# Prologue and weight-staging rework: six landing buffers, the high-half weight split moved to GpSimd, a layer-dependent lag in the normalisation pipeline, and a smaller matmul group

A Trainium2 kernel in raw Bass, reviewed for correctness before it was run.

## The reference

~~~python
import numpy as np
import jax
import jax.numpy as jnp
def _softmax(x, axis=-1):
    return jax.nn.softmax(x, axis=axis)
def _gelu(x):
    return jax.nn.gelu(x, approximate=True)
def _silu(x):
    return jax.nn.silu(x)
def _sigmoid(x):
    return jax.nn.sigmoid(x)
def _layernorm(x, axis=-1, eps=1e-5):
    m = jnp.mean(x, axis=axis, keepdims=True)
    v = jnp.var(x, axis=axis, keepdims=True)
    return (x - m) / jnp.sqrt(v + eps)
def _scatter_add(tgt, idx, src, axis=0):
    return tgt.at[idx].add(src)
def _segment_sum(src, seg, n):
    return jax.ops.segment_sum(src, seg, n)
kernel_name = 'mk_conv_preact_d4_conv_nhwc1024_ceb4d6'
def setup_inputs(seed: int = 0):
    np.random.seed(seed)
    _w = jnp.asarray
    def _rec_inputs():
        import jax
        import jax.numpy as jnp
        _gk = jax.random.key(seed)
        x = 7.22e-05 + 1 * jax.random.normal(jax.random.fold_in(_gk, 1), (64, 16, 8, 1024), jnp.float32)
        return x
    x = _rec_inputs()
    def _L0_conv_setup():
        import jax, jax.numpy as jnp
        import numpy as np
        B, C, N, D = (64, 16, 8, 1024)
        key = jax.random.key(seed)
        k1, k2, k3 = jax.random.split(key, 3)
        coeffs = jax.random.normal(k1, (B, C, N, D), dtype=jnp.float32)
        bound = 1.0 / np.sqrt(D)
        W = jax.random.uniform(k2, (D, D), dtype=jnp.float32, minval=-bound, maxval=bound)
        b = jax.random.uniform(k3, (D,), dtype=jnp.float32, minval=-bound, maxval=bound)
        threshold = jnp.float32(0.1)
        return {'coeffs': coeffs, 'W': W, 'b': b, 'threshold': threshold}
    _L0_conv_all = _L0_conv_setup()
    _L0_conv_in = {k: v for k, v in _L0_conv_all.items() if k in ('W', 'b', 'threshold', )}
    del _L0_conv_all
    def _L1_conv_setup():
        import jax, jax.numpy as jnp
        import numpy as np
        B, C, N, D = (64, 16, 8, 1024)
        key = jax.random.key(seed)
        k1, k2, k3 = jax.random.split(key, 3)
        coeffs = jax.random.normal(k1, (B, C, N, D), dtype=jnp.float32)
        bound = 1.0 / np.sqrt(D)
        W = jax.random.uniform(k2, (D, D), dtype=jnp.float32, minval=-bound, maxval=bound)
        b = jax.random.uniform(k3, (D,), dtype=jnp.float32, minval=-bound, maxval=bound)
        threshold = jnp.float32(0.1)
        return {'coeffs': coeffs, 'W': W, 'b': b, 'threshold': threshold}
    _L1_conv_all = _L1_conv_setup()
    _L1_conv_in = {k: v for k, v in _L1_conv_all.items() if k in ('W', 'b', 'threshold', )}
    del _L1_conv_all
    def _L2_conv_setup():
        import jax, jax.numpy as jnp
        import numpy as np
        B, C, N, D = (64, 16, 8, 1024)
        key = jax.random.key(seed)
        k1, k2, k3 = jax.random.split(key, 3)
        coeffs = jax.random.normal(k1, (B, C, N, D), dtype=jnp.float32)
        bound = 1.0 / np.sqrt(D)
        W = jax.random.uniform(k2, (D, D), dtype=jnp.float32, minval=-bound, maxval=bound)
        b = jax.random.uniform(k3, (D,), dtype=jnp.float32, minval=-bound, maxval=bound)
        threshold = jnp.float32(0.1)
        return {'coeffs': coeffs, 'W': W, 'b': b, 'threshold': threshold}
    _L2_conv_all = _L2_conv_setup()
    _L2_conv_in = {k: v for k, v in _L2_conv_all.items() if k in ('W', 'b', 'threshold', )}
    del _L2_conv_all
    def _L3_conv_setup():
        import jax, jax.numpy as jnp
        import numpy as np
        B, C, N, D = (64, 16, 8, 1024)
        key = jax.random.key(seed)
        k1, k2, k3 = jax.random.split(key, 3)
        coeffs = jax.random.normal(k1, (B, C, N, D), dtype=jnp.float32)
        bound = 1.0 / np.sqrt(D)
        W = jax.random.uniform(k2, (D, D), dtype=jnp.float32, minval=-bound, maxval=bound)
        b = jax.random.uniform(k3, (D,), dtype=jnp.float32, minval=-bound, maxval=bound)
        threshold = jnp.float32(0.1)
        return {'coeffs': coeffs, 'W': W, 'b': b, 'threshold': threshold}
    _L3_conv_all = _L3_conv_setup()
    _L3_conv_in = {k: v for k, v in _L3_conv_all.items() if k in ('W', 'b', 'threshold', )}
    del _L3_conv_all
    return {
        "x": x,
        "L0_conv_W": _L0_conv_in["W"],
        "L0_conv_b": _L0_conv_in["b"],
        "L0_conv_threshold": _L0_conv_in["threshold"],
        "L1_conv_W": _L1_conv_in["W"],
        "L1_conv_b": _L1_conv_in["b"],
        "L1_conv_threshold": _L1_conv_in["threshold"],
        "L2_conv_W": _L2_conv_in["W"],
        "L2_conv_b": _L2_conv_in["b"],
        "L2_conv_threshold": _L2_conv_in["threshold"],
        "L3_conv_W": _L3_conv_in["W"],
        "L3_conv_b": _L3_conv_in["b"],
        "L3_conv_threshold": _L3_conv_in["threshold"],
    }
def reference(x, L0_conv_W, L0_conv_b, L0_conv_threshold, L1_conv_W, L1_conv_b, L1_conv_threshold, L2_conv_W, L2_conv_b, L2_conv_threshold, L3_conv_W, L3_conv_b, L3_conv_threshold):
    import jax
    import jax.numpy as jnp
    def _L0_conv_ref(coeffs, W, b, threshold):
        import jax, jax.numpy as jnp
        import numpy as np
        B, C, N, D = (64, 16, 8, 1024)
        gate = jax.nn.sigmoid(jnp.einsum('bcnd,ed->bcne', coeffs, W) + b)
        gated = coeffs * gate
        return jnp.where(jnp.abs(gated) < threshold, jnp.float32(0.0), gated)
    def _L1_conv_ref(coeffs, W, b, threshold):
        import jax, jax.numpy as jnp
        import numpy as np
        B, C, N, D = (64, 16, 8, 1024)
        gate = jax.nn.sigmoid(jnp.einsum('bcnd,ed->bcne', coeffs, W) + b)
        gated = coeffs * gate
        return jnp.where(jnp.abs(gated) < threshold, jnp.float32(0.0), gated)
    def _L2_conv_ref(coeffs, W, b, threshold):
        import jax, jax.numpy as jnp
        import numpy as np
        B, C, N, D = (64, 16, 8, 1024)
        gate = jax.nn.sigmoid(jnp.einsum('bcnd,ed->bcne', coeffs, W) + b)
        gated = coeffs * gate
        return jnp.where(jnp.abs(gated) < threshold, jnp.float32(0.0), gated)
    def _L3_conv_ref(coeffs, W, b, threshold):
        import jax, jax.numpy as jnp
        import numpy as np
        B, C, N, D = (64, 16, 8, 1024)
        gate = jax.nn.sigmoid(jnp.einsum('bcnd,ed->bcne', coeffs, W) + b)
        gated = coeffs * gate
        return jnp.where(jnp.abs(gated) < threshold, jnp.float32(0.0), gated)
    def _gn(v, G=32, eps=1e-5):
        B_, H_, W_, C_ = v.shape
        g = v.reshape(B_, H_, W_, G, C_ // G)
        m = jnp.mean(g, axis=(1, 2, 4), keepdims=True)
        s = jnp.var(g, axis=(1, 2, 4), keepdims=True)
        return ((g - m) / jnp.sqrt(s + eps)).reshape(v.shape)
    def _ln_c(v, eps=1e-6):
        m = jnp.mean(v, axis=-1, keepdims=True)
        s = jnp.var(v, axis=-1, keepdims=True)
        return (v - m) / jnp.sqrt(s + eps)
    def _ln_t(v, eps=1e-5):
        m = jnp.mean(v, axis=-1, keepdims=True)
        s = jnp.var(v, axis=-1, keepdims=True)
        return (v - m) / jnp.sqrt(s + eps)
    def _to_tokens(v):
        B_, H_, W_, C_ = v.shape
        return v.reshape(B_, H_ * W_, C_)
    def _from_tokens(t, like):
        return t.reshape(like.shape)
    x = x + _L0_conv_ref(_gn(x), L0_conv_W, L0_conv_b, L0_conv_threshold)
    x = x + _L1_conv_ref(_gn(x), L1_conv_W, L1_conv_b, L1_conv_threshold)
    x = x + _L2_conv_ref(_gn(x), L2_conv_W, L2_conv_b, L2_conv_threshold)
    x = x + _L3_conv_ref(_gn(x), L3_conv_W, L3_conv_b, L3_conv_threshold)
    return x
_drawn_inputs = setup_inputs
def setup_inputs(seed=0):
    import zlib
    import numpy as np
    out = dict(_drawn_inputs(seed))
    spreads = {}
    factors = {'L0_conv_b': 8.0, 'L1_conv_b': 26.46, 'L2_conv_b': 33.386, 'L3_conv_b': 40.787}
    for name, (base, spread) in spreads.items():
        noise = np.random.default_rng([zlib.crc32(name.encode()), seed]).standard_normal(out[name].shape)
        drawn = base * np.exp(spread * noise) if base else spread * noise
        out[name] = jnp.asarray(drawn.astype(out[name].dtype))
    for name, factor in factors.items():
        out[name] = (out[name] * factor).astype(out[name].dtype)
    return out
~~~

## The kernel before

This version passed the check below.

~~~python
from contextlib import ExitStack
import concourse.bass as bass
from concourse import mybir
P = 128
F32 = mybir.dt.float32
F16 = mybir.dt.float16
U32 = mybir.dt.uint32
ALU = mybir.AluOpType
ACT = mybir.ActivationFunctionType
LAYERS = 4
SAMPLES = 4
N_IN_SAMPLE = 128
ROWS = SAMPLES * N_IN_SAMPLE
EPS = 1e-5
X_SCALE = 256.0
W_SUM_LIMIT = 16384.0
W_SUM_FLOOR = 1e-30
GROUP = 5
TURN = 32
def build(nc, x_dram, w_dram, b_dram, thr_dram, out_dram):
    blocks, chunks = x_dram.shape[0], x_dram.shape[1]
    tiles = chunks
    steps_per_block = LAYERS * tiles
    piece = chunks * P
    with ExitStack() as ctx:
        def sb(name, shape, dt):
            return ctx.enter_context(nc.sbuf_tensor(name, shape, dt))
        def sem(name):
            return ctx.enter_context(nc.semaphore(name))
        w_hi = sb("w_hi", [P, LAYERS, tiles, piece], F16)
        w_lo = sb("w_lo", [P, LAYERS, tiles, piece], F16)
        resid = sb("resid", [P, chunks, ROWS], F32)
        normed = sb("normed", [P, chunks, ROWS], F32)
        n_hi = sb("n_hi", [P, 2, chunks, ROWS], F16)
        n_lo = sb("n_lo", [P, 2, chunks, ROWS], F16)
        gated = sb("gated", [P, 2, ROWS], F32)
        stage = sb("stage", [P, 4, ROWS], F32)
        stats = sb("stats", [P, 3, TURN], F32)
        stats_turned = sb("stats_turned", [P, 3, TURN], F32)
        group_stats = sb("group_stats", [P, 2, 2], F32)
        coef_turned = sb("coef_turned", [P, 2, 2], F32)
        coef = sb("coef", [P, 2, 2, TURN], F32)
        minus_half = sb("minus_half", [P, 1], F32)
        eps = sb("eps", [P, 1], F32)
        bias = sb("bias", [P, LAYERS, tiles], F32)
        threshold = sb("threshold", [P, LAYERS], F32)
        w_sum = sb("w_sum", [P, LAYERS, tiles], F32)
        w_max = sb("w_max", [P, LAYERS, tiles], F32)
        w_inv = sb("w_inv", [P, LAYERS, tiles], F32)
        w_scale = sb("w_scale", [P, LAYERS, tiles], F32)
        w_unscale = sb("w_unscale", [P, LAYERS, tiles], F32)
        z_scale = sb("z_scale", [P, LAYERS, tiles], F32)
        banks = ctx.enter_context(nc.psum_tensor("banks", [P, tiles, ROWS], F32))
        products = sem("products")
        gates = sem("gates")
        gated_ready = sem("gated_ready")
        magnitudes = sem("magnitudes")
        kept = sem("kept")
        summed = sem("summed")
        stats_ready = sem("stats_ready")
        turned = sem("turned")
        aggregated = sem("aggregated")
        inv_std = sem("inv_std")
        coef_ready = sem("coef_ready")
        spread = sem("spread")
        normed_ready = sem("normed_ready")
        hi_ready = sem("hi_ready")
        lo_ready = sem("lo_ready")
        var_eps = sem("var_eps")
        x_loaded = [sem(f"x_loaded{k}") for k in range(chunks)]
        stored = [sem(f"stored{j}") for j in range(4)]
        w_loaded = [sem(f"w_loaded{j}") for j in range(2)]
        w_summed = sem("w_summed")
        w_max_ready = sem("w_max_ready")
        w_limited = sem("w_limited")
        w_inverted = sem("w_inverted")
        w_scaled = sem("w_scaled")
        w_hi_ready = sem("w_hi_ready")
        w_ready = sem("w_ready")
        w_unscaled = sem("w_unscaled")
        z_scales = sem("z_scales")
        constants = sem("constants")
        params = sem("params")
        def stage_piece(q):
            return stage[:, 2 * (q % 2):2 * (q % 2) + 2, :].rearrange("p a n -> p (a n)")
        def of_sample(ap, s):
            return ap.rearrange("p (h r q) -> p h r q", h=2, q=2)[:, s // 2, :, s % 2]
        def first_tile(blk, layer):
            return blk * steps_per_block + layer * tiles
        block = ctx.enter_context(nc.Block())
        @block.sync
        def _(sp):
            def load_x(blk, k):
                sp.dma_start(resid[:, k, :], x_dram[blk, k]).then_inc(x_loaded[k], 16)
            def load_w(q):
                if q >= 2:
                    sp.wait_ge(w_ready, q - 1)
                sp.dma_start(stage_piece(q), w_dram[q // tiles, q % tiles]).then_inc(w_loaded[q % 2], 16)
            def turn_over(blk, more):
                for k in range(chunks):
                    sp.wait_ge(summed, first_tile(blk, LAYERS - 1) + k + 1)
                    if more:
                        load_x(blk + 1, k)
                    sp.dma_start(out_dram[blk, k], stage[:, k % 4, :]).then_inc(stored[k % 4], 16)
            load_w(0)
            load_w(1)
            load_x(0, 0)
            load_x(0, 1)
            sp.dma_start(bias[:], b_dram).then_inc(params, 16)
            sp.dma_start(threshold[:], thr_dram).then_inc(params, 16)
            for k in range(2, chunks):
                load_x(0, k)
            for q in range(2, LAYERS * tiles):
                load_w(q)
            turn_over(0, True)
            with sp.Fori(1, blocks - 1) as blk:
                turn_over(blk, True)
            turn_over(blocks - 1, False)
            for j in range(4):
                sp.wait_ge(stored[j], 16 * blocks * chunks // 4)
        @block.tensor
        def _(pe):
            def wait_w(layer, e, first):
                if first:
                    pe.wait_ge(w_ready, layer * tiles + e + 1)
            def add_chunk(layer, e, k):
                for w, n in ((w_hi, n_hi), (w_hi, n_lo), (w_lo, n_hi)):
                    last = nc.tensor.matmul(
                        banks[:, e, :], w[:, layer, e, k * P:(k + 1) * P], n[:, layer % 2, k, :],
                        start=(k == 0 and w is w_hi and n is n_hi), stop=(k == chunks - 1 and w is w_lo))
                if k == chunks - 1:
                    last.then_inc(products, 1)
            def layer_products(blk, layer, first):
                base = first_tile(blk, layer)
                for k in range(chunks):
                    pe.wait_ge(lo_ready, base + k + 1)
                    for e in range(GROUP):
                        if k == 0:
                            wait_w(layer, e, first)
                            if not (first and layer == 0):
                                pe.wait_ge(kept, base - tiles + e + 1)
                        add_chunk(layer, e, k)
                for e in range(GROUP, tiles):
                    wait_w(layer, e, first)
                    if not (first and layer == 0):
                        pe.wait_ge(kept, base - tiles + e + 1)
                    for k in range(chunks):
                        add_chunk(layer, e, k)
            for layer in range(LAYERS):
                layer_products(0, layer, True)
            with pe.Fori(1, blocks) as blk:
                for layer in range(LAYERS):
                    layer_products(blk, layer, False)
        @block.scalar
        def _(act):
            def sum_piece(q):
                layer, e = divmod(q, tiles)
                act.wait_ge(w_loaded[q % 2], 16 * (q // 2 + 1))
                nc.scalar.activation(w_hi[:, layer, e, :], stage_piece(q), ACT.Abs,
                                     accum_out=w_sum[:, layer, e:e + 1]).then_inc(w_summed, 1)
            def split_piece(q):
                layer, e = divmod(q, tiles)
                act.wait_ge(w_scaled, q + 1)
                nc.scalar.activation(w_hi[:, layer, e, :], stage_piece(q), ACT.Copy,
                                     scale=w_scale[:, layer, e:e + 1]).then_inc(w_hi_ready, 1)
            def gate(blk, layer, e):
                t = first_tile(blk, layer) + e
                act.wait_ge(products, t + 1)
                nc.scalar.activation(banks[:, e, :], banks[:, e, :], ACT.Sigmoid,
                                     bias=bias[:, layer, e:e + 1],
                                     scale=z_scale[:, layer, e:e + 1]).then_inc(gates, 1)
            def magnitude(blk, layer, e):
                t = first_tile(blk, layer) + e
                act.wait_ge(gated_ready, t + 1)
                nc.scalar.activation(banks[:, e, :], gated[:, e % 2, :], ACT.Abs).then_inc(magnitudes, 1)
            def normalise(n, k):
                act.wait_ge(spread, n + 1)
                for s in range(SAMPLES):
                    last = nc.scalar.activation(
                        of_sample(normed[:, k, :], s), of_sample(resid[:, k, :], s), ACT.Identity,
                        scale=coef[:, k % 2, 0, s:s + 1], bias=coef[:, k % 2, 1, s:s + 1])
                last.then_inc(normed_ready, 1)
            def high_part(n, k, half):
                act.wait_ge(normed_ready, n + 1)
                nc.scalar.activation(n_hi[:, half, k, :], normed[:, k, :], ACT.Copy,
                                     scale=X_SCALE).then_inc(hi_ready, 1)
            def finish(blk, layer, first=False, more=True):
                last_layer = layer == LAYERS - 1
                to_norm = first_tile(blk, layer) + tiles
                if first:
                    act.wait_ge(z_scales, layer + 1)
                for s in range(tiles + 2):
                    if s < tiles:
                        gate(blk, layer, s)
                    if s >= 2 and more:
                        normalise(to_norm + s - 2, s - 2)
                    if s < tiles:
                        magnitude(blk, layer, s)
                    if s >= 2 and more:
                        high_part(to_norm + s - 2, s - 2, (layer + 1) % 2)
                    if first and not last_layer:
                        if s < tiles:
                            sum_piece((layer + 1) * tiles + s)
                        if 1 <= s <= tiles:
                            split_piece((layer + 1) * tiles + s - 1)
            act.wait_ge(params, 32)
            for k in range(chunks):
                sum_piece(k)
                normalise(k, k)
                high_part(k, k, 0)
                split_piece(k)
            for layer in range(LAYERS):
                finish(0, layer, first=True)
            with act.Fori(1, blocks - 1) as blk:
                for layer in range(LAYERS):
                    finish(blk, layer)
            for layer in range(LAYERS):
                finish(blocks - 1, layer, more=layer < LAYERS - 1)
        @block.vector
        def _(dve):
            def gating(blk, layer, e):
                t = first_tile(blk, layer) + e
                dve.wait_ge(gates, t + 1)
                nc.vector.tensor_tensor(gated[:, e % 2, :], normed[:, e, :], banks[:, e, :],
                                        ALU.mult).then_inc(gated_ready, 1)
            def keep(blk, layer, e):
                t = first_tile(blk, layer) + e
                dve.wait_ge(magnitudes, t + 1)
                nc.vector.scalar_tensor_tensor(
                    out=gated[:, e % 2, :], in0=banks[:, e, :], scalar=threshold[:, layer:layer + 1],
                    in1=gated[:, e % 2, :], op0=ALU.is_ge, op1=ALU.mult).then_inc(kept, 1)
            def statistics(n, k):
                for h in range(2):
                    half = resid[:, k, h * 2 * N_IN_SAMPLE:(h + 1) * 2 * N_IN_SAMPLE]
                    last = nc.vector.bn_stats(
                        stats[:, :, 2 * h:2 * h + 2].rearrange("p v s -> p s v"), half)
                last.then_inc(stats_ready, 1)
                dve.wait_ge(stats_ready, n + 1)
                nc.vector.transpose(stats_turned[:].rearrange("p v c -> p (v c)"),
                                    stats[:].rearrange("p v c -> p (v c)")).then_inc(turned, 1)
                dve.wait_ge(constants, 3)
                dve.wait_ge(turned, n + 1)
                nc.vector.bn_aggr(group_stats[:, k % 2, :],
                                  stats_turned[:].rearrange("p v c -> p c v")).then_inc(aggregated, 1)
            def spread_coef(n, k):
                dve.wait_ge(coef_ready, n + 1)
                nc.vector.transpose(coef[:, k % 2, :, :],
                                    coef_turned[:, k % 2, :].unsqueeze(2).to_broadcast([P, 2, TURN]))\
                    .then_inc(spread, 1)
            def low_part(n, k, half):
                dve.wait_ge(hi_ready, n + 1)
                nc.vector.scalar_tensor_tensor(
                    out=n_lo[:, half, k, :], in0=normed[:, k, :], scalar=X_SCALE,
                    in1=n_hi[:, half, k, :], op0=ALU.mult, op1=ALU.subtract).then_inc(lo_ready, 1)
            def scale_piece(q):
                layer, e = divmod(q, tiles)
                col = slice(e, e + 1)
                dve.wait_ge(w_limited, q + 1)
                nc.vector.reciprocal(w_inv[:, layer, col], w_max[:, layer, col]).then_inc(w_inverted, 1)
                dve.wait_ge(w_inverted, q + 1)
                nc.vector.tensor_scalar(w_scale[:, layer, col].bitcast(U32), w_inv[:, layer, col].bitcast(U32),
                                        0x7F800000, None, ALU.bitwise_and).then_inc(w_scaled, 1)
            def low_piece(q):
                layer, e = divmod(q, tiles)
                dve.wait_ge(w_hi_ready, q + 1)
                nc.vector.scalar_tensor_tensor(
                    out=w_lo[:, layer, e, :], in0=stage_piece(q), scalar=w_scale[:, layer, e:e + 1],
                    in1=w_hi[:, layer, e, :], op0=ALU.mult, op1=ALU.subtract).then_inc(w_ready, 1)
            def layer_scales(layer):
                nc.vector.reciprocal(w_unscale[:, layer, :], w_scale[:, layer, :]).then_inc(w_unscaled, 1)
                dve.wait_ge(w_unscaled, layer + 1)
                nc.vector.tensor_scalar(z_scale[:, layer, :], w_unscale[:, layer, :], 1.0 / X_SCALE, None,
                                        ALU.mult).then_inc(z_scales, 1)
            def finish(blk, layer, first=False, more=True):
                last_layer = layer == LAYERS - 1
                to_norm = first_tile(blk, layer) + tiles
                for s in range(tiles + 2):
                    if s >= 2 and more:
                        spread_coef(to_norm + s - 2, s - 2)
                    if 2 <= s < tiles and not more:
                        dve.wait_ge(summed, first_tile(blk, layer) + s - 1)
                    if s < tiles:
                        gating(blk, layer, s)
                    if 1 <= s <= tiles and more:
                        if last_layer:
                            dve.wait_ge(x_loaded[s - 1], 16 * (blk + 2))
                        else:
                            dve.wait_ge(summed, first_tile(blk, layer) + s)
                        statistics(to_norm + s - 1, s - 1)
                    if s < tiles:
                        keep(blk, layer, s)
                    if s >= 2 and more:
                        low_part(to_norm + s - 2, s - 2, (layer + 1) % 2)
                    if first and not last_layer:
                        if s < tiles:
                            scale_piece((layer + 1) * tiles + s)
                        if 1 <= s <= tiles:
                            low_piece((layer + 1) * tiles + s - 1)
                        if s == tiles:
                            layer_scales(layer + 1)
            nc.vector.memset(minus_half[:], -0.5).then_inc(constants, 1)
            nc.vector.memset(eps[:], EPS).then_inc(constants, 1)
            nc.vector.memset(stats[:], 1.0).then_inc(constants, 1)
            dve.wait_ge(constants, 3)
            dve.wait_ge(params, 32)
            for k in range(chunks + 1):
                if k < chunks:
                    dve.wait_ge(x_loaded[k], 16)
                    statistics(k, k)
                    scale_piece(k)
                    spread_coef(k, k)
                    low_part(k, k, 0)
                    low_piece(k)
            layer_scales(0)
            for layer in range(LAYERS):
                finish(0, layer, first=True)
            with dve.Fori(1, blocks - 1) as blk:
                for layer in range(LAYERS):
                    finish(blk, layer)
            for layer in range(LAYERS):
                finish(blocks - 1, layer, more=layer < LAYERS - 1)
        @block.gpsimd
        def _(pool):
            def coefficients(n, k):
                ring = k % 2
                mean, var = group_stats[:, ring, 0:1], group_stats[:, ring, 1:2]
                std_inv, shift = coef_turned[:, ring, 0:1], coef_turned[:, ring, 1:2]
                pool.wait_ge(aggregated, n + 1)
                nc.gpsimd.tensor_tensor(var, var, eps[:], ALU.add).then_inc(var_eps, 1)
                pool.wait_ge(var_eps, n + 1)
                nc.gpsimd.tensor_tensor(std_inv, var, minus_half[:], ALU.pow).then_inc(inv_std, 1)
                pool.wait_ge(constants, 3)
                pool.wait_ge(inv_std, n + 1)
                nc.gpsimd.tensor_scalar(shift, mean, std_inv, -1.0, ALU.mult, ALU.mult).then_inc(coef_ready, 1)
            def add(blk, layer, e, first):
                t = first_tile(blk, layer) + e
                pool.wait_ge(kept, t + 1)
                if layer < LAYERS - 1:
                    out = resid[:, e, :]
                else:
                    out = stage[:, e % 4, :]
                    if not first:
                        pool.wait_ge(stored[e % 4], 32 * blk + 16 * (e // 4))
                    elif e >= 4:
                        pool.wait_ge(stored[e % 4], 16)
                nc.gpsimd.tensor_tensor(out, resid[:, e, :], gated[:, e % 2, :], ALU.add).then_inc(summed, 1)
            def limit_piece(q):
                layer, e = divmod(q, tiles)
                col = slice(e, e + 1)
                pool.wait_ge(w_summed, q + 1)
                nc.gpsimd.partition_all_reduce(w_max[:, layer, col], w_sum[:, layer, col], P,
                                               bass.bass_isa.ReduceOp.max).then_inc(w_max_ready, 1)
                pool.wait_ge(w_max_ready, q + 1)
                nc.gpsimd.tensor_scalar(w_max[:, layer, col], w_max[:, layer, col], 1.0 / W_SUM_LIMIT,
                                        W_SUM_FLOOR, ALU.mult, ALU.max).then_inc(w_limited, 1)
            def finish(blk, layer, first=False, more=True):
                to_norm = first_tile(blk, layer) + tiles
                for s in range(tiles + 1):
                    if s >= 1 and more:
                        if s < tiles:
                            coefficients(to_norm + s - 1, s - 1)
                    if s < tiles:
                        add(blk, layer, s, first)
                    if s == tiles and more:
                        coefficients(to_norm + s - 1, s - 1)
                    if first and layer < LAYERS - 1 and s < tiles:
                        limit_piece((layer + 1) * tiles + s)
            pool.wait_ge(constants, 3)
            for k in range(chunks):
                limit_piece(k)
                coefficients(k, k)
            for layer in range(LAYERS):
                finish(0, layer, first=True)
            with pool.Fori(1, blocks - 1) as blk:
                for layer in range(LAYERS):
                    finish(blk, layer)
            for layer in range(LAYERS):
                finish(blocks - 1, layer, more=layer < LAYERS - 1)
def kernel(**inputs):
    import numpy as np
    import concourse.bacc as bacc
    from concourse.bass_utils import run_bass_kernel_spmd
    x = np.asarray(inputs["x"])
    d = x.shape[-1]
    chunks, blocks = d // P, x.shape[0] // SAMPLES
    xt = x.reshape(blocks, 2, 2, N_IN_SAMPLE, chunks, P).transpose(0, 4, 5, 1, 3, 2)
    w = [np.asarray(inputs[f"L{i}_conv_W"]).reshape(chunks, P, chunks, P).transpose(0, 3, 2, 1)
         for i in range(LAYERS)]
    b = [np.asarray(inputs[f"L{i}_conv_b"]).reshape(chunks, P).T for i in range(LAYERS)]
    thr = [np.broadcast_to(np.asarray(inputs[f"L{i}_conv_threshold"]).reshape(1, 1), (P, 1))
           for i in range(LAYERS)]
    arrays = {
        "x_t": np.ascontiguousarray(xt).reshape(blocks, chunks, P, ROWS),
        "w_t": np.ascontiguousarray(np.stack(w)).reshape(LAYERS, chunks, P, chunks * P),
        "b_t": np.ascontiguousarray(np.stack(b, axis=1)),
        "thr_t": np.ascontiguousarray(np.concatenate(thr, axis=1)),
    }
    nc = bacc.Bacc("TRN2", target_bir_lowering=False, num_devices=1)
    args = [nc.dram_tensor(name, a.shape, mybir.dt.from_np(a.dtype), kind="ExternalInput").ap()
            for name, a in arrays.items()]
    out = nc.dram_tensor("out_t", (blocks, chunks, P, ROWS), F32, kind="ExternalOutput").ap()
    build(nc, *args, out)
    r = run_bass_kernel_spmd(nc, [arrays], core_ids=[0])
    got = r.results[0]["out_t"].reshape(blocks, chunks, P, 2, N_IN_SAMPLE, 2)
    return np.ascontiguousarray(got.transpose(0, 3, 5, 4, 1, 2)).reshape(x.shape)
~~~

## The change

The change shortens the start-up phase by letting the first layer's weight pieces land in six buffers instead of two. Four of these are fp32 views of the second halves of `n_hi` and `n_lo`, which layer 0 does not yet need. The fp16 high-part split of the weights moves from ScalarE to GpSimd, and x and W loads are interleaved. In the last layer, statistics of the next block trail by one more step, so that the reload of `resid` can hide behind other work. `GROUP` drops to 3 so that fewer output tiles wait on the incoming chunks.

~~~diff
--- before.py
+++ after.py
@@ -14,9 +14,9 @@
 EPS = 1e-5
 X_SCALE = 256.0
 W_SUM_LIMIT = 16384.0
 W_SUM_FLOOR = 1e-30
-GROUP = 5
+GROUP = 3
 TURN = 32
 def build(nc, x_dram, w_dram, b_dram, thr_dram, out_dram):
     blocks, chunks = x_dram.shape[0], x_dram.shape[1]
     tiles = chunks
@@ -68,9 +68,9 @@
         lo_ready = sem("lo_ready")
         var_eps = sem("var_eps")
         x_loaded = [sem(f"x_loaded{k}") for k in range(chunks)]
         stored = [sem(f"stored{j}") for j in range(4)]
-        w_loaded = [sem(f"w_loaded{j}") for j in range(2)]
+        w_loaded = [sem(f"w_loaded{j}") for j in range(6)]
         w_summed = sem("w_summed")
         w_max_ready = sem("w_max_ready")
         w_limited = sem("w_limited")
         w_inverted = sem("w_inverted")
@@ -80,10 +80,21 @@
         w_unscaled = sem("w_unscaled")
         z_scales = sem("z_scales")
         constants = sem("constants")
         params = sem("params")
+        spare = [half[:, 1, 4 * j:4 * j + 4, :].rearrange("p a n -> p (a n)").bitcast(F32)
+                 for half in (n_hi, n_lo) for j in range(2)]
+        landings = [stage[:, 2 * j:2 * j + 2, :].rearrange("p a n -> p (a n)") for j in range(2)] + spare
+        def landing(q):
+            return q % len(landings) if q < tiles else q % 2
+        def before(q):
+            return max((r for r in range(q) if landing(r) == landing(q)), default=None)
+        def loads_until(q):
+            return 16 * sum(landing(r) == landing(q) for r in range(q + 1))
         def stage_piece(q):
-            return stage[:, 2 * (q % 2):2 * (q % 2) + 2, :].rearrange("p a n -> p (a n)")
+            return landings[landing(q)]
+        def lag(layer):
+            return 2 if layer == LAYERS - 1 else 1
         def of_sample(ap, s):
             return ap.rearrange("p (h r q) -> p h r q", h=2, q=2)[:, s // 2, :, s % 2]
         def first_tile(blk, layer):
             return blk * steps_per_block + layer * tiles
@@ -92,26 +103,24 @@
         def _(sp):
             def load_x(blk, k):
                 sp.dma_start(resid[:, k, :], x_dram[blk, k]).then_inc(x_loaded[k], 16)
             def load_w(q):
-                if q >= 2:
-                    sp.wait_ge(w_ready, q - 1)
-                sp.dma_start(stage_piece(q), w_dram[q // tiles, q % tiles]).then_inc(w_loaded[q % 2], 16)
+                if before(q) is not None:
+                    sp.wait_ge(w_ready, before(q) + 1)
+                sp.dma_start(stage_piece(q), w_dram[q // tiles, q % tiles]).then_inc(w_loaded[landing(q)], 16)
             def turn_over(blk, more):
                 for k in range(chunks):
                     sp.wait_ge(summed, first_tile(blk, LAYERS - 1) + k + 1)
                     if more:
                         load_x(blk + 1, k)
                     sp.dma_start(out_dram[blk, k], stage[:, k % 4, :]).then_inc(stored[k % 4], 16)
-            load_w(0)
-            load_w(1)
-            load_x(0, 0)
-            load_x(0, 1)
-            sp.dma_start(bias[:], b_dram).then_inc(params, 16)
-            sp.dma_start(threshold[:], thr_dram).then_inc(params, 16)
-            for k in range(2, chunks):
+            for k in range(chunks):
                 load_x(0, k)
-            for q in range(2, LAYERS * tiles):
+                load_w(k)
+                if k == GROUP:
+                    sp.dma_start(bias[:], b_dram).then_inc(params, 16)
+                    sp.dma_start(threshold[:], thr_dram).then_inc(params, 16)
+            for q in range(tiles, LAYERS * tiles):
                 load_w(q)
             turn_over(0, True)
             with sp.Fori(1, blocks - 1) as blk:
                 turn_over(blk, True)
@@ -154,16 +163,11 @@
         @block.scalar
         def _(act):
             def sum_piece(q):
                 layer, e = divmod(q, tiles)
-                act.wait_ge(w_loaded[q % 2], 16 * (q // 2 + 1))
+                act.wait_ge(w_loaded[landing(q)], loads_until(q))
                 nc.scalar.activation(w_hi[:, layer, e, :], stage_piece(q), ACT.Abs,
                                      accum_out=w_sum[:, layer, e:e + 1]).then_inc(w_summed, 1)
-            def split_piece(q):
-                layer, e = divmod(q, tiles)
-                act.wait_ge(w_scaled, q + 1)
-                nc.scalar.activation(w_hi[:, layer, e, :], stage_piece(q), ACT.Copy,
-                                     scale=w_scale[:, layer, e:e + 1]).then_inc(w_hi_ready, 1)
             def gate(blk, layer, e):
                 t = first_tile(blk, layer) + e
                 act.wait_ge(products, t + 1)
                 nc.scalar.activation(banks[:, e, :], banks[:, e, :], ACT.Sigmoid,
@@ -188,28 +192,25 @@
                 last_layer = layer == LAYERS - 1
                 to_norm = first_tile(blk, layer) + tiles
                 if first:
                     act.wait_ge(z_scales, layer + 1)
-                for s in range(tiles + 2):
+                for s in range(tiles + lag(layer) + 1):
+                    k = s - lag(layer) - 1
                     if s < tiles:
                         gate(blk, layer, s)
-                    if s >= 2 and more:
-                        normalise(to_norm + s - 2, s - 2)
+                    if k >= 0 and more:
+                        normalise(to_norm + k, k)
                     if s < tiles:
                         magnitude(blk, layer, s)
-                    if s >= 2 and more:
-                        high_part(to_norm + s - 2, s - 2, (layer + 1) % 2)
-                    if first and not last_layer:
-                        if s < tiles:
-                            sum_piece((layer + 1) * tiles + s)
-                        if 1 <= s <= tiles:
-                            split_piece((layer + 1) * tiles + s - 1)
-            act.wait_ge(params, 32)
+                    if k >= 0 and more:
+                        high_part(to_norm + k, k, (layer + 1) % 2)
+                    if first and not last_layer and s < tiles:
+                        sum_piece((layer + 1) * tiles + s)
             for k in range(chunks):
                 sum_piece(k)
                 normalise(k, k)
                 high_part(k, k, 0)
-                split_piece(k)
+            act.wait_ge(params, 32)
             for layer in range(LAYERS):
                 finish(0, layer, first=True)
             with act.Fori(1, blocks - 1) as blk:
                 for layer in range(LAYERS):
@@ -273,46 +274,49 @@
                                         ALU.mult).then_inc(z_scales, 1)
             def finish(blk, layer, first=False, more=True):
                 last_layer = layer == LAYERS - 1
                 to_norm = first_tile(blk, layer) + tiles
-                for s in range(tiles + 2):
-                    if s >= 2 and more:
-                        spread_coef(to_norm + s - 2, s - 2)
-                    if 2 <= s < tiles and not more:
+                piece0 = (layer + 1) * tiles
+                for s in range(tiles + lag(layer) + 1):
+                    c, k = s - lag(layer), s - lag(layer) - 1
+                    if first and not last_layer and 1 <= s <= tiles:
+                        scale_piece(piece0 + s - 1)
+                    if k >= 0 and more:
+                        spread_coef(to_norm + k, k)
+                    if 2 <= s < tiles and last_layer:
                         dve.wait_ge(summed, first_tile(blk, layer) + s - 1)
                     if s < tiles:
                         gating(blk, layer, s)
-                    if 1 <= s <= tiles and more:
+                    if 0 <= c < tiles and more:
                         if last_layer:
-                            dve.wait_ge(x_loaded[s - 1], 16 * (blk + 2))
+                            dve.wait_ge(x_loaded[c], 16 * (blk + 2))
                         else:
-                            dve.wait_ge(summed, first_tile(blk, layer) + s)
-                        statistics(to_norm + s - 1, s - 1)
+                            dve.wait_ge(summed, first_tile(blk, layer) + c + 1)
+                        statistics(to_norm + c, c)
                     if s < tiles:
                         keep(blk, layer, s)
-                    if s >= 2 and more:
-                        low_part(to_norm + s - 2, s - 2, (layer + 1) % 2)
-                    if first and not last_layer:
-                        if s < tiles:
-                            scale_piece((layer + 1) * tiles + s)
-                        if 1 <= s <= tiles:
-                            low_piece((layer + 1) * tiles + s - 1)
+                    if k >= 0 and more:
+                        low_part(to_norm + k, k, (layer + 1) % 2)
+                    if first and not last_layer and 1 <= s <= tiles:
+                        low_piece(piece0 + s - 1)
                         if s == tiles:
                             layer_scales(layer + 1)
             nc.vector.memset(minus_half[:], -0.5).then_inc(constants, 1)
             nc.vector.memset(eps[:], EPS).then_inc(constants, 1)
             nc.vector.memset(stats[:], 1.0).then_inc(constants, 1)
             dve.wait_ge(constants, 3)
-            dve.wait_ge(params, 32)
             for k in range(chunks + 1):
                 if k < chunks:
                     dve.wait_ge(x_loaded[k], 16)
                     statistics(k, k)
+                if k > 0:
+                    low_part(k - 1, k - 1, 0)
+                    low_piece(k - 1)
+                if k < chunks:
                     scale_piece(k)
                     spread_coef(k, k)
-                    low_part(k, k, 0)
-                    low_piece(k)
             layer_scales(0)
+            dve.wait_ge(params, 32)
             for layer in range(LAYERS):
                 finish(0, layer, first=True)
             with dve.Fori(1, blocks - 1) as blk:
                 for layer in range(LAYERS):
@@ -352,24 +356,31 @@
                                                bass.bass_isa.ReduceOp.max).then_inc(w_max_ready, 1)
                 pool.wait_ge(w_max_ready, q + 1)
                 nc.gpsimd.tensor_scalar(w_max[:, layer, col], w_max[:, layer, col], 1.0 / W_SUM_LIMIT,
                                         W_SUM_FLOOR, ALU.mult, ALU.max).then_inc(w_limited, 1)
+            def split_piece(q):
+                layer, e = divmod(q, tiles)
+                pool.wait_ge(w_scaled, q + 1)
+                nc.gpsimd.tensor_scalar(w_hi[:, layer, e, :], stage_piece(q), w_scale[:, layer, e:e + 1], 1.0,
+                                        ALU.mult, ALU.mult).then_inc(w_hi_ready, 1)
             def finish(blk, layer, first=False, more=True):
                 to_norm = first_tile(blk, layer) + tiles
-                for s in range(tiles + 1):
-                    if s >= 1 and more:
-                        if s < tiles:
-                            coefficients(to_norm + s - 1, s - 1)
+                piece0 = (layer + 1) * tiles
+                for s in range(tiles + lag(layer)):
+                    c = s - lag(layer)
+                    if first and layer < LAYERS - 1 and s >= 1:
+                        split_piece(piece0 + s - 1)
+                    if c >= 0 and more:
+                        coefficients(to_norm + c, c)
                     if s < tiles:
                         add(blk, layer, s, first)
-                    if s == tiles and more:
-                        coefficients(to_norm + s - 1, s - 1)
                     if first and layer < LAYERS - 1 and s < tiles:
-                        limit_piece((layer + 1) * tiles + s)
+                        limit_piece(piece0 + s)
             pool.wait_ge(constants, 3)
             for k in range(chunks):
+                coefficients(k, k)
                 limit_piece(k)
-                coefficients(k, k)
+                split_piece(k)
             for layer in range(LAYERS):
                 finish(0, layer, first=True)
             with pool.Fori(1, blocks - 1) as blk:
                 for layer in range(LAYERS):
~~~

## The check

The check is the build for the chip, then a run in the instruction-level simulator with its race detector on. The run must end, and the outputs must be finite and agree with the reference within bounds. The ways it can end:

A. it passes
B. a data race: two accesses to the same memory (SBUF, PSUM or DRAM) that nothing orders, a PSUM bank conflict among them
C. a semaphore race: a wait that different increments can meet, or an increment or clear that is not ordered with a wait and can change what the wait sees
D. deadlock or hang: instructions wait on each other for ever, whether the build finds the cycle, the simulator stops, or the run times out
E. NaN or inf turns up in an output or on the way
F. wrong values: finite, but they differ from the reference by more than the check allows
G. a read of memory that was never written or still holds another tile's data, or an access out of bounds
H. the build refuses the kernel: no space, an operand or instruction that the hardware rules do not allow, or a check of the builder such as low-precision accumulation
I. the chip stops the program with an error

## The review, before the run

The least trusted place is the reuse of `n_hi[:, 1]` and `n_lo[:, 1]` as fp32 landings.

**Landing views.** Each spare is 4 × 512 fp16 = 4096 bytes, which is 1024 fp32 and equals `piece`. The merged dimension is contiguous and the start is 4-byte aligned. The one build risk is a `bitcast` that changes element size. The old code only bitcast fp32 to U32.

**Landing counts.** Pieces 0..5 use slots 0..5, 6 and 7 use slots 0 and 1, and later pieces use `q % 2`.
- `before(6)=0`, `before(7)=1`, `before(8)=6`, `before(10)=8`.
- `loads_until` gives 16, 32, 48 for q = 0, 6, 8, matching SP's issue order.
- SP waits `w_ready >= before(q)+1`. That increment follows `low_piece`, which waits for Pool's split, hence for `w_scaled`, `w_limited`, `w_summed` and `w_loaded`. All three readers are done, and no two loads on one semaphore overlap.

**Spare slots against activations.** Layer 0's matmuls read half 0 only.
- The first overwrite of half 1 is `high_part(8, 0, 1)` at ACT step s=2, after `gate(0, 0, 2)`. That gate needs `products >= 3`, and PE had waited `w_ready >= 3`, so piece 2 is finished.
- Chunks 4..7 hold piece 3 and are written from s=6, later still.
- `n_lo[:, 1]` holds pieces 4 and 5. Its writer is DVE, after its own `low_piece`, which already waited for Pool.

**`w_hi`.** ACT writes the throwaway Abs, then Pool overwrites it after `w_scaled >= q+1`, which follows `w_summed`. DVE reads after `w_hi_ready`, and PE reads after `w_ready`. The Pool `tensor_scalar` has the same operand form as the existing `shift` instruction. The scale is a power of two, so the split value is unchanged, and `low_piece` subtracts whatever rounding occurred.

**Prologue deadlock.** For chunk k, Pool runs coefficients, limit, split. DVE runs statistics(k), low parts of k-1, scale(k), spread(k). ACT runs sum, normalise, high part.
- Low parts of k-1 need only split and high part of k-1, which need scale and spread of k-1.
- `load_x(0, 7)` sits behind SP's wait for `w_ready >= 1`, reached in DVE trip k=1.
- No cycle exists. The params are issued at k=3, before any SP wait.

**First-block finish.** At step s, DVE's `scale_piece(piece0+s-1)` needs Pool's limit from step s-1. Pool's `split_piece` opens step s and needs only that scale. ACT's `sum_piece(piece0+s)` needs `low_piece(piece0+s-2)` from DVE step s-1 or earlier. Pool's s=1..8 covers all eight splits.

**Last layer, lag 2.** DVE step s reads coefficients of s-3, which Pool made at step s-1. Pool step s needs statistics(s-2) from DVE step s, placed before `keep`. The loops end at s=9 on Pool and s=10 on ACT and DVE, so all eight chunks are normalised.

**`gated` ring.** `gating(s)` must follow `add(s-2)`. With lag 2 the `x_loaded` wait comes too late, but the condition is now `2 <= s < tiles and last_layer`, which waits `summed >= first + s-1`. Other layers still get this from statistics in step s-1. Layer boundaries are covered by the waits for chunks 6 and 7.

**Other rings.** `coef`, `coef_turned`, `group_stats` and `stats_turned` keep the order spread(n), then statistics(n+1). `normed[k]` is rewritten only after `magnitude(k)` waited for `gated_ready`.

**PSUM.** `GROUP=3` reorders matmuls among eight separate 2 KiB banks. The `kept` wait still precedes each `start` except those of block 0, layer 0.

**`stage` in block 0, layer 3.** Pool's add follows `kept`, which DVE issues after `low_piece(31)`; the earlier version relied on the same order.

**Parameters.** `threshold` and `bias` are first used after the moved `params` waits.

Chances: A 89%, B 3%, C 1%, D 2%, E 0.5%, F 1%, G 0.5%, H 2.5%, I 0.5%.

Forecast: A

## The result

The version passed the check.

## Which parts matter

Each of these was run through the same check:

- the change without its part at lines 105 to 165 (from `load_w(0)`) of the kernel before: deadlocked ("DeadlockException: Deadlock detected! / simulate(): machine quiescent with 65 timeline(s) still parked — deadlock: /   core 0 I-2095: parked on DeviceAcquire { device: Engine { engine: Activation, component: WAIT_STAGE }, role: OTHER, parts: DeviceParts { mask: 65535, mode: 0 } }")
- the change without its part at lines 277 to 298 (from `for s in range(tiles + 2):`) of the kernel before: deadlocked ("DeadlockException: Deadlock detected! / simulate(): machine quiescent with 26 timeline(s) still parked — deadlock: /   core 0 I-1148: parked on SemWait { wait: SyncWait { sync_type: semaphore, id: 114, ant_name: Some("lo_ready"), wait_mode: sem_ge_reg, wait_value: None, wait_reg: Some("PE_tmp_1144") }, receive_overhead_ns: 12 }")

## Why

The version passed. The two runs with a part left out point to two agreements between engines that the pass depends on.

**Landing slots and their counts.** SP signals `w_loaded[landing(q)]`, and ACT waits with `act.wait_ge(w_loaded[landing(q)], loads_until(q))`. Slot 0 carries pieces 0, 6, 8 and so on, so piece 6 is announced at 32 and piece 8 at 48. A slot is refilled only after `sp.wait_ge(w_ready, before(q) + 1)`. That increment follows `low_piece`, which waits for Pool's split, which in turn follows ACT's sum.

The first run restored the old part from `load_w(0)` on, including the old wait on `w_loaded[q % 2]` for `16 * (q // 2 + 1)`. It deadlocked. The code gives this count:
- In ACT order, `sum_piece(4)` comes before every later sum, and it would wait for `w_loaded[0] >= 48`.
- In SP order, the third load on that semaphore is piece 8, which stands behind `w_ready >= 7`.
- DVE can reach only `w_ready` 4, because `scale_piece(4)` needs ACT's fifth sum.

So ACT waits for SP, and SP waits through DVE and Pool for ACT. The tool message shows only an Activation `WAIT_STAGE` acquisition, which fits this but does not name the wait.

**The same lag on every engine.** In layer 3 `lag(layer)` is 2. In ACT step s the order is `gate(s)`, `normalise(s-3)`, `magnitude(s)`, `high_part(s-3)`. In DVE step s, `gating(s)` comes before `low_part(s-3)`. The magnitude that stands ahead of the high part therefore has its gated tile already.

The second run restored DVE's old loop body and deadlocked. By the code:
- In DVE order, `low_part` of chunk 0 sits in step 2, ahead of `gating` of tile 3 in step 3.
- In ACT order, `magnitude` of tile 3 comes before `high_part` of chunk 0, both in step 3.
- DVE waits on `hi_ready` from that high part. ACT waits on `gated_ready` from that gating.

The report names a `lo_ready` wait with a PE register. This fits PE parked inside its `Fori`, wanting the first low part of block 1, which DVE never issues.

**The `gated` ring.** With lag 2, the reload wait in step s concerns chunk s-2 and stands after `gating(s)`. It no longer protects `gated[:, s % 2, :]`. The condition `2 <= s < tiles and last_layer` closes this by waiting for `summed` to cover `add(s-2)` before `gating(s)`. Keeping `not more` there would have left at least `gating(2)`, which no `spread_coef` of this layer precedes, free to overwrite a tile that Pool may still be reading. That slip was not run.

**Borrowed halves.** Pieces 2 to 5 lie in half 1, and layer 0's matmuls read half 0. The first `high_part` into half 1 stands at ACT step 2, behind `gate(0, 0, 2)`. That gate needs three products, and PE had waited for `w_ready >= 3`. Chunk 4, over piece 3, is written at step 6. `n_lo` half 1 is written by DVE after its own `low_piece` calls.

**Prologue.** DVE handles `low_part(k - 1)` and `low_piece(k - 1)` before `scale_piece(k)`. These wait for ACT's and Pool's work on chunk k-1, which needs nothing from DVE later than trip k-1, so SP's first wait, `w_ready >= 1`, is met in trip 1.

**What is not settled.** The first run restored the load order, the sum's wait and an unused ACT function together. The count shows the wait alone is enough to deadlock, but it was not run alone. No run isolates `GROUP = 3`, the borrowed buffers or the new `summed` condition.

## On a chip

Nothing shown was run on a chip. The GpSimd `tensor_scalar` that now writes fp16 `w_hi` was seen only in the simulator, though `low_piece` subtracts the stored value and so, by the code, absorbs a difference in rounding. The reads of the landing buffers wait, directly or through ACT's sum, for the full DMA count with one semaphore per slot, which is what the Trainium skill's "DMA: Bandwidth & Descriptors" asks for.

## The review in hindsight

The forecast was right. The deciding steps were the landing counts, worked with numbers ("loads_until gives 16, 32, 48 for q = 0, 6, 8"), and the prologue walk that found no cycle.

There is one real gap. Under "Last layer, lag 2" the review checked coefficients, statistics and loop ends, but not the tightest pairing. `low_part(s-3)` on DVE waits for `high_part(s-3)` on ACT, which stands behind `magnitude(s)`, which needs `gating(s)`. The second run with a part left out deadlocks, and the code's order places that deadlock there. Writing the DVE and ACT steps side by side for s = 2 and 3 would have shown that DVE at the old lag deadlocks against ACT at the new one.

The review put the least trust in the fp32 views of `n_hi` and `n_lo`, which built and passed. Both runs with a part left out broke on agreement between engines instead.

## What to carry to other kernels

When staging slots are renumbered, recompute for each slot the loads it has seen, and check that every waiter uses the same numbering. A wait left on the old rule here matched a load that could not be issued yet, and the run with the old part back deadlocked. When one stage of a pipeline is delayed by a step, check the delay on every engine and walk two adjacent steps side by side, since DVE left at the old lag deadlocked here. Check also which buffers the delayed wait used to protect, as with `gated`.
